# Per-tile layer-one residual and layernorm statistics on the Vector engine, without the spacer writes, in the hand-synchronised two-layer GNN kernel

A Trainium2 kernel in raw Bass, reviewed for correctness before it was run.

## The reference

~~~python
import numpy as np
import jax
import jax.numpy as jnp
def _softmax(x, axis=-1):
    return jax.nn.softmax(x, axis=axis)
def _gelu(x):
    return jax.nn.gelu(x, approximate=True)
def _silu(x):
    return jax.nn.silu(x)
def _sigmoid(x):
    return jax.nn.sigmoid(x)
def _layernorm(x, axis=-1, eps=1e-05):
    m = jnp.mean(x, axis=axis, keepdims=True)
    v = jnp.var(x, axis=axis, keepdims=True)
    return (x - m) / jnp.sqrt(v + eps)
def _scatter_add(tgt, idx, src, axis=0):
    return tgt.at[idx].add(src)
def _segment_sum(src, seg, n):
    return jax.ops.segment_sum(src, seg, n)
kernel_name = 'mk_adj_preln_d2_adj_r2_13f6dd'
def setup_inputs(seed: int=0):
    np.random.seed(seed)
    _w = jnp.asarray
    def _rec_inputs():
        import jax
        import jax.numpy as jnp
        _gk = jax.random.key(seed)
        x = 0.5 + 0.2887 * jax.random.normal(jax.random.fold_in(_gk, 1), (2048, 512), jnp.float32)
        _a = jax.random.bernoulli(jax.random.fold_in(_gk, 2), 0.0078125, (2048, 2048))
        _a = jnp.logical_or(_a, jnp.swapaxes(_a, -1, -2))
        _a = jnp.logical_or(_a, jnp.eye(2048, dtype=bool))
        _af = _a.astype(jnp.float32)
        _af = _af * jax.random.uniform(jax.random.fold_in(_gk, 3), (2048, 2048), jnp.float32, 0.05, 1)
        adj = _af
        return (x, adj)
    x, adj = _rec_inputs()
    def _L0_gnn_setup():
        import jax, jax.numpy as jnp
        import numpy as np
        NBITS = 4
        N_NODES = 4096
        IN_F = 512
        OUT_F = 512
        def _act_quant(x, alpha, b):
            n = float(2 ** b - 1)
            xd = x / alpha
            xc = jnp.minimum(xd, 1.0)
            xq = jnp.round(xc * n) / n
            return xq * alpha
        def _weight_quant(w, alpha, b):
            n = float(2 ** b - 1)
            wd = w / alpha
            wc = jnp.clip(wd, -1.0, 1.0)
            wq = jnp.round(jnp.abs(wc) * n) / n * jnp.sign(wc)
            return wq * alpha
        key = jax.random.key(seed)
        k1, k2, k3 = jax.random.split(key, 3)
        stdv = 1.0 / np.sqrt(OUT_F)
        inp = {'input': jax.random.uniform(k1, (N_NODES, IN_F), dtype=jnp.float32), 'adj': jax.random.uniform(k2, (N_NODES, N_NODES), dtype=jnp.float32), 'adj_scaling_factor': jnp.float32(2.0), 'weight': jax.random.uniform(k3, (IN_F, OUT_F), minval=-stdv, maxval=stdv, dtype=jnp.float32), 'wgt_alpha': jnp.float32(3.0), 'act_alpha': jnp.float32(1.0), 'act_alpha2': jnp.float32(1.0)}
        return inp
    _L0_gnn_all = _L0_gnn_setup()
    _L0_gnn_in = {k: v for k, v in _L0_gnn_all.items() if k in ('adj_scaling_factor', 'weight', 'wgt_alpha', 'act_alpha', 'act_alpha2')}
    del _L0_gnn_all
    def _L1_gnn_setup():
        import jax, jax.numpy as jnp
        import numpy as np
        N = 4096
        D = 512
        def adjacent_mat(adj):
            adj = adj + jnp.eye(adj.shape[0], dtype=adj.dtype)
            deg = jnp.sum(adj, axis=1)
            dinv = jnp.where(deg > 0, deg ** (-0.5), 0.0).astype(adj.dtype)
            return dinv[:, None] * adj * dinv[None, :]
        key = jax.random.key(seed)
        k1, k2 = jax.random.split(key)
        x = jax.random.normal(k1, (N, D), dtype=jnp.float32)
        Coefficient2 = 1e-08 * jnp.ones((N, N), dtype=jnp.float32)
        A = jax.random.uniform(k2, (N, N), dtype=jnp.float32)
        return {'x': x, 'Coefficient2': Coefficient2, 'A': A}
    _L1_gnn_all = _L1_gnn_setup()
    _L1_gnn_in = {k: v for k, v in _L1_gnn_all.items() if k in ()}
    del _L1_gnn_all
    return {'x': x, 'adj': adj, 'L0_gnn_adj_scaling_factor': _L0_gnn_in['adj_scaling_factor'], 'L0_gnn_weight': _L0_gnn_in['weight'], 'L0_gnn_wgt_alpha': _L0_gnn_in['wgt_alpha'], 'L0_gnn_act_alpha': _L0_gnn_in['act_alpha'], 'L0_gnn_act_alpha2': _L0_gnn_in['act_alpha2']}
def reference(x, adj, L0_gnn_adj_scaling_factor, L0_gnn_weight, L0_gnn_wgt_alpha, L0_gnn_act_alpha, L0_gnn_act_alpha2):
    import jax
    import jax.numpy as jnp
    def _L0_gnn_ref(input, adj, adj_scaling_factor, weight, wgt_alpha, act_alpha, act_alpha2):
        import jax, jax.numpy as jnp
        import numpy as np
        NBITS = 4
        N_NODES = 4096
        IN_F = 512
        OUT_F = 512
        def _act_quant(x, alpha, b):
            n = float(2 ** b - 1)
            xd = x / alpha
            xc = jnp.minimum(xd, 1.0)
            xq = jnp.round(xc * n) / n
            return xq * alpha
        def _weight_quant(w, alpha, b):
            n = float(2 ** b - 1)
            wd = w / alpha
            wc = jnp.clip(wd, -1.0, 1.0)
            wq = jnp.round(jnp.abs(wc) * n) / n * jnp.sign(wc)
            return wq * alpha
        bit = NBITS
        wb = bit - 1
        mean = jax.lax.stop_gradient(jnp.mean(weight))
        std = jax.lax.stop_gradient(jnp.std(weight, ddof=1))
        w_norm = (weight - mean) / std
        weight_q = _weight_quant(w_norm, wgt_alpha, wb)
        x = _act_quant(input, act_alpha, bit)
        wgt_delta = wgt_alpha / (2 ** (bit - 1) - 1)
        act_delta = act_alpha / (2 ** bit - 1)
        support = jnp.matmul(x / act_delta, weight_q / wgt_delta)
        support = support * act_delta * wgt_delta
        support = jax.nn.relu(support)
        support_q = _act_quant(support, act_alpha2, bit)
        support_delta = act_alpha2 / (2 ** bit - 1)
        output = jnp.matmul(adj / adj_scaling_factor, support_q / support_delta)
        return output * adj_scaling_factor * support_delta
    def _L1_gnn_ref(x, Coefficient2, A):
        import jax, jax.numpy as jnp
        import numpy as np
        N = 4096
        D = 512
        def adjacent_mat(adj):
            adj = adj + jnp.eye(adj.shape[0], dtype=adj.dtype)
            deg = jnp.sum(adj, axis=1)
            dinv = jnp.where(deg > 0, deg ** (-0.5), 0.0).astype(adj.dtype)
            return dinv[:, None] * adj * dinv[None, :]
        A_c = jax.lax.stop_gradient(A)
        adj = adjacent_mat((A_c + A_c.T) * 0.5)
        y = Coefficient2 @ adj
        y = y @ x
        return y
    h = jnp.maximum(_layernorm(x, axis=-1), 0.0)
    x = x + _L0_gnn_ref(h, adj, L0_gnn_adj_scaling_factor, L0_gnn_weight, L0_gnn_wgt_alpha, L0_gnn_act_alpha, L0_gnn_act_alpha2)
    h = jnp.maximum(_layernorm(x, axis=-1), 0.0)
    x = x + _L1_gnn_ref(h, adj, adj)
    return x
_drawn_inputs = setup_inputs
def setup_inputs(seed=0):
    import zlib
    import numpy as np
    out = dict(_drawn_inputs(seed))
    spreads = {}
    factors = {}
    for name, (base, spread) in spreads.items():
        noise = np.random.default_rng([zlib.crc32(name.encode()), seed]).standard_normal(out[name].shape)
        drawn = base * np.exp(spread * noise) if base else spread * noise
        out[name] = jnp.asarray(drawn.astype(out[name].dtype))
    for name, factor in factors.items():
        out[name] = (out[name] * factor).astype(out[name].dtype)
    return out
~~~

## The kernel before

This version failed with a data race:

~~~text
RaceCondition: Single-core race (core 0)
WRITE(pause) without proper synchronization with prior op WRITE(pause) which is DVE instruction #242, but this WRITE is only synchronized with DVE instructions through #241.
Prior Instruction I-1346 : DVE Memset wait:S[chain]>=75 out=[dt.float32@pause_set:[[1, 128], [1, 1]]] mode=Const constant=0 
Current Instruction I-1348 : DVE Memset out=[dt.float32@pause_set:[[1, 128], [1, 1]]] mode=Const constant=0  update:S[chain]++1
~~~

~~~python
import numpy as np
import concourse.bass as bass
from concourse import mybir
from contextlib import ExitStack
P = 128
N = 2048
D = 512
T = N // P
KD = D // P
W = N // 2
B = W // P
UNITS = 2 * T
PAIR = 2 * N
RING = 6
EARLY = 6
ACT_LEVELS = 2 ** 4 - 1
WGT_LEVELS = 2 ** 3 - 1
SA = 256.0
SG = 256.0
SZ = 32.0
GROUPS = (0, 2, 6, 10, T)
LATE_GROUPS = (0, 13, 15, T)
MAGIC = 1.5 * 2.0 ** 23
EPS = 1e-5
ACT_COPIES = 4
def gnn_kernel(nc, x, adj, adj_scale, weight, wgt_alpha, act_alpha, act_alpha2, out):
    f32, f16 = mybir.dt.float32, mybir.dt.float16
    ALU, ACT = mybir.AluOpType, mybir.ActivationFunctionType
    ds = bass.ds
    ctx = ExitStack()
    with ctx:
        def sb(name, cols, dt=f32):
            return ctx.enter_context(nc.sbuf_tensor(name, [P, cols], dt))
        def pb(name, cols, dt=f32):
            return ctx.enter_context(nc.psum_tensor(name, [P, cols], dt))
        def sem(name):
            return ctx.enter_context(nc.semaphore(name))
        at = sb("at", T * PAIR, f16)
        feat = sb("feat", T * D)
        featp = feat[:, :].bitcast(f16)
        small = sb("small", T * D, f16)
        a_in = sb("a_in", 4 * W)
        zp = a_in[:, :].bitcast(f16)
        split = sb("split", 2 * 2 * W, f16)
        splitf = split[:, :].bitcast(f32)
        tmp = sb("tmp", 2 * D)
        junk = tmp[:, 0:D].bitcast(f16)
        ident = sb("ident", P, f16)
        ident32 = sb("ident32", P)
        mean_of = sb("mean_of", P)
        scal = sb("scal", 4)
        rec = sb("rec", 4)
        cst = sb("cst", 8)
        c_act, c_sup, c_out, c_wgt = cst[:, 0:1], cst[:, 1:2], cst[:, 2:3], cst[:, 3:4]
        pos_magic, b_wgt = cst[:, 4:5], cst[:, 5:6]
        st = sb("st", 8 * 6)
        mv = sb("mv", T * 2)
        mv3 = mv[:, :].rearrange("p (t two) -> p t two", two=2)
        pause = sb("pause", 1)
        var = sb("var", 2 * T)
        inv = sb("inv", 2 * T)
        nt1 = sb("nt1", 2 * T)
        nt2 = sb("nt2", 2 * T)
        rowsum = sb("rowsum", UNITS)
        mask = sb("mask", T)
        rd = sb("rd", T)
        shift = sb("shift", T)
        cz = sb("cz", T)
        wstat = sb("wstat", 4)
        def late(tile, off, cols, dt):
            v = at[:, tile * PAIR + off:tile * PAIR + off + cols * (2 if dt == f32 else 1)]
            return v.bitcast(f32) if dt == f32 else v
        acc = late(15, 0, N, f32)
        w_raw = late(14, 0, KD * D, f32)
        w_int = late(13, 0, KD * D, f16)
        hq = [late(13, 2048 + 1024 * k, 2 * D, f16) for k in range(2)]
        xq = [late(12, 2048 * k, 2 * D, f32) for k in range(2)]
        sq = [late(11, 2048 * k, 2 * D, f32) for k in range(2)]
        hT = [late(10, 1024 * k, 2 * D, f16) for k in range(2)]
        ps_a = pb("ps_a", 2 * D)
        ps_b = pb("ps_b", 2 * D)
        ps_p = pb("ps_p", 2 * D)
        ps_h = pb("ps_h", D)
        ps_m = pb("ps_m", D)
        BANK = [ps_a[:, 0:D], ps_a[:, D:2 * D], ps_b[:, 0:D], ps_b[:, D:2 * D], ps_h[:, :], ps_m[:, :],
                ps_p[:, 0:D], ps_p[:, D:2 * D]]
        def turn_bank(u):
            return ps_a if u < EARLY or u % 2 == 0 else ps_b
        def turn_before(u):
            return u if u <= EARLY else u - 1
        hT_ps_bank = [ps_h[:, :].bitcast(f16), ps_m[:, :].bitcast(f16)]
        def sup_bank(t):
            return ps_b[:, (t % 2) * D:(t % 2 + 1) * D]
        def l0_bank(r):
            return ps_p[:, (r % 2) * D:(r % 2 + 1) * D]
        scal_in = sem("scal_in")
        w_in = [sem("w_in0"), sem("w_in1")]
        x_in = [sem(f"x_in{n}") for n in range(T // 2)]
        a_arr = [sem(f"a_arr{k}") for k in range(RING)]
        s_arr = [sem(f"s_arr{k}") for k in range(4)]
        x1_stored = [sem(f"x1_stored{t}") for t in range(T)]
        x1_back = [sem(f"x1_back{k}") for k in range(4)]
        out_stored = sem("out_stored")
        consts = sem("consts")
        chain = sem("chain")
        magic_set = sem("magic_set")
        var_ready = sem("var_ready")
        sd_ready = sem("sd_ready")
        wst_ready = sem("wst_ready")
        wst_ps = sem("wst_ps")
        w_scaled = sem("w_scaled")
        w_ready = sem("w_ready")
        c_wgt_ready = sem("c_wgt_ready")
        shift_ready = sem("shift_ready")
        xn_ready = sem("xn_ready")
        xq_ready = sem("xq_ready")
        hq_ready = sem("hq_ready")
        hT_ps = sem("hT_ps")
        hT_ready = sem("hT_ready")
        hT_moved = sem("hT_moved")
        sup_ps = sem("sup_ps")
        sup_out = sem("sup_out")
        sup_clamped = sem("sup_clamped")
        sq_ready = sem("sq_ready")
        turned = sem("turned")
        rs_done = sem("rs_done")
        athi = sem("athi")
        atlo = sem("atlo")
        acc_done = sem("acc_done")
        col_ps = sem("col_ps")
        prod_done = sem("prod_done")
        x1_ready = sem("x1_ready")
        gt_ready = sem("gt_ready")
        ghi = sem("ghi")
        g_ready = sem("g_ready")
        sum_ready = sem("sum_ready")
        shi = sem("shi")
        slo = sem("slo")
        half_used = sem("half_used")
        z_ps = sem("z_ps")
        zhi = sem("zhi")
        z_ready = sem("z_ready")
        y_done = sem("y_done")
        y_out = sem("y_out")
        block = ctx.enter_context(nc.Block())
        x_tiles = x.rearrange("(t p) d -> p t d", p=P)
        out_tiles = out.rearrange("(t p) d -> p t d", p=P)
        feat3 = feat[:, :].rearrange("p (t d) -> p t d", d=D)
        at4 = at[:, :].rearrange("p (r two i) -> p r two i", two=2, i=N)
        def unit_in(u):
            k = u % RING
            return a_in[:, k * W:(k + 1) * W] if k < 4 else splitf[:, (k - 4) * W:(k - 3) * W]
        SLOT = (2, 3, 0, 1)
        def sum_in(v):
            k = SLOT[v % 4]
            return a_in[:, k * W:(k + 1) * W]
        def used(v):
            return v - v // T + 1
        def part(k, lo):
            return split[:, (2 * k + lo) * W:(2 * k + lo + 1) * W]
        def at_half(r, lo, h):
            return at[:, r * PAIR + lo * N + h * W:r * PAIR + lo * N + (h + 1) * W]
        def at_block(r, lo, j):
            return at[:, ds(r * PAIR + lo * N + j * P, P)]
        def at_across(h, lo, j):
            return at4[:, B * h:B * (h + 1), lo, j * P:(j + 1) * P]
        def g_part(t, lo):
            return featp[:, ds(t * 2 * D + lo * D, D)]
        def z_part(j, lo):
            if j < B:
                return small[:, (2 * j + lo) * D:(2 * j + lo + 1) * D]
            return zp[:, (2 * (j - B) + lo) * D:(2 * (j - B) + lo + 1) * D]
        def arrivals(u):
            return 16 * (u // RING + 1)
        @block.sync
        def _(sp):
            for h in range(2):
                sp.dma_start(w_raw[:, 2 * h * D:2 * (h + 1) * D].rearrange("p (k d) -> p k d", d=D),
                             weight.rearrange("(k p) d -> p k d", p=P)[:, 2 * h:2 * h + 2, :]).then_inc(w_in[h], 16)
            for n in range(T // 2):
                sp.dma_start(feat3[:, 2 * n:2 * n + 2, :], x_tiles[:, 2 * n:2 * n + 2, :]).then_inc(x_in[n], 16)
            def rows(u):
                sp.dma_start(unit_in(u), adj[(u // 2) * P:(u // 2 + 1) * P, (u % 2) * W:(u % 2 + 1) * W])\
                  .then_inc(a_arr[u % RING], 16)
            def rows_again(u):
                sp.wait_ge(turned, u - RING + 1)
                sp.wait_ge(rs_done, u - RING + 1)
                sp.wait_ge(acc_done, u - RING + 1)
                rows(u)
            def store_x1(t):
                sp.wait_ge(x1_ready, t + 1)
                sp.dma_start(out_tiles[:, t:t + 1, :], feat3[:, t:t + 1, :]).then_inc(x1_stored[t], 16)
            def sums(v):
                h, j = v // T, v % T
                sp.dma_start(sum_in(v), adj[j * P:(j + 1) * P, h * W:(h + 1) * W]).then_inc(s_arr[v % 4], 16)
            def first_sums(v, last_user):
                sp.wait_ge(turned, last_user + 1)
                sp.wait_ge(rs_done, last_user + 1)
                sp.wait_ge(acc_done, last_user + 1)
                sums(v)
            for u in range(RING):
                rows(u)
            for u in range(RING, 2 * RING):
                rows_again(u)
            for r in range(10):
                rows_again(2 * r + 2 * RING)
                rows_again(2 * r + 2 * RING + 1)
                store_x1(r)
            first_sums(0, 26)
            first_sums(1, 27)
            store_x1(10)
            store_x1(11)
            first_sums(2, 30)
            first_sums(3, 31)
            store_x1(12)
            for v in range(4, UNITS):
                if v in (4, 5, 6):
                    store_x1(v + 9)
                sp.wait_ge(slo, v - 3)
                sums(v)
            sp.wait_ge(z_ps, 2 * B)
            for k in range(4):
                for t in range(4 * k, 4 * k + 4):
                    sp.wait_ge(x1_stored[t], 16)
                sp.dma_start(feat3[:, 4 * k:4 * k + 4, :], out_tiles[:, 4 * k:4 * k + 4, :]).then_inc(x1_back[k], 16)
            for t in range(T):
                sp.wait_ge(y_out, t + 1)
                sp.dma_start(out_tiles[:, t:t + 1, :], feat3[:, t:t + 1, :]).then_inc(out_stored, 16)
            sp.wait_ge(out_stored, 16 * T)
        @block.gpsimd
        def _(pool):
            nc.gpsimd.memset(mean_of[:, :], 1.0 / P).then_inc(consts, 1)
            nc.gpsimd.memset(ident32[:, :], 0.0).then_inc(consts, 1)
            pool.wait_ge(consts, 2)
            nc.gpsimd.affine_select(out=ident32[:, :], in_=ident32[:, :], compare_op=ALU.not_equal, fill=1.0,
                                    base=0, pattern=[[-1, P]], channel_multiplier=1).then_inc(consts, 1)
            pool.wait_ge(consts, 3)
            nc.gpsimd.tensor_copy(ident[:, :], ident32[:, :]).then_inc(consts, 1)
            def rows_out(n):
                pool.wait_ge(xq_ready, n + 1)
                if n >= 2:
                    pool.wait_ge(hT_ps, n - 1)
                nc.gpsimd.tensor_scalar(hq[n % 2], xq[n % 2], -MAGIC, 1.0, ALU.add, ALU.mult).then_inc(hq_ready, 1)
            def support_out(m):
                pool.wait_ge(sup_clamped, m + 1)
                nc.gpsimd.tensor_scalar(small[:, 2 * m * D:2 * (m + 1) * D], sq[m % 2], -MAGIC, 1.0,
                                        ALU.add, ALU.mult).then_inc(sq_ready, 1)
            def accumulate(u):
                half = acc[:, (u % 2) * W:(u % 2 + 1) * W]
                pool.wait_ge(a_arr[u % RING], arrivals(u))
                if u < 2:
                    nc.gpsimd.tensor_scalar(half, unit_in(u), 0.0, 1.0, ALU.add, ALU.mult).then_inc(acc_done, 1)
                else:
                    pool.wait_ge(acc_done, u - 1)
                    nc.gpsimd.tensor_tensor(half, half, unit_in(u), ALU.add).then_inc(acc_done, 1)
            for n in range(T // 2):
                rows_out(n)
                if n >= 3:
                    support_out(n - 3)
            for m in range(T // 2 - 3, T // 2):
                support_out(m)
            for u in range(UNITS):
                accumulate(u)
        @block.scalar
        def _(act):
            for n, v in enumerate((adj_scale, wgt_alpha, act_alpha, act_alpha2)):
                act.dma_start(scal[:, n:n + 1], v.partition_broadcast(P)).then_inc(scal_in, 16)
            def root(n, a, b):
                act.wait_ge(var_ready, n)
                nc.scalar.activation(nt1[:, a:b], var[:, a:b], ACT.Sqrt).then_inc(sd_ready, 1)
            def row_sum(u):
                act.wait_ge(a_arr[u % RING], arrivals(u))
                if u:
                    act.wait_ge(rs_done, u)
                nc.scalar.activation(junk, unit_in(u), ACT.Copy, accum_out=rowsum[:, u:u + 1]).then_inc(rs_done, 1)
            def hi_turned(u):
                act.wait_ge(turned, u + 1)
                nc.scalar.activation(at_half(u // 2, 0, u % 2), turn_bank(u)[:, :], ACT.Copy, scale=SA)\
                  .then_inc(athi, 1)
            def normalise(n):
                if 2 * n in GROUPS:
                    act.wait_ge(shift_ready, GROUPS.index(2 * n) + 1)
                if n >= 2:
                    act.wait_ge(hq_ready, n - 1)
                for t in (2 * n, 2 * n + 1):
                    last = nc.scalar.activation(xq[n % 2][:, (t % 2) * D:(t % 2 + 1) * D], feat[:, t * D:(t + 1) * D],
                                                ACT.Relu, bias=shift[:, t:t + 1], scale=rd[:, t:t + 1])
                last.then_inc(xn_ready, 1)
            def copy_transposes(m):
                act.wait_ge(hT_ps, m + 1)
                if m >= 2:
                    act.wait_ge(sup_ps, 2 * (m - 1))
                nc.scalar.activation(hT[m % 2], hT_ps_bank[m % 2], ACT.Copy).then_inc(hT_ready, 1)
            def scale_support(m):
                for t in (2 * m, 2 * m + 1):
                    act.wait_ge(sup_ps, t + 1)
                    if m >= 2:
                        act.wait_ge(sq_ready, m - 1)
                    nc.scalar.activation(sq[m % 2][:, (t % 2) * D:(t % 2 + 1) * D], sup_bank(t), ACT.Identity,
                                         bias=pos_magic, scale=c_sup).then_inc(sup_out, 1)
            def group_root(g):
                root(g + 1, GROUPS[g] + (g > 0), GROUPS[g + 1] + 1)
            act.wait_ge(magic_set, 1)
            group_root(0)
            normalise(0)
            act.wait_ge(c_wgt_ready, 1)
            for h in range(2):
                half = w_raw[:, 2 * h * D:2 * (h + 1) * D]
                nc.scalar.activation(half, half, ACT.Identity, bias=b_wgt, scale=c_wgt).then_inc(w_scaled, 1)
                if h == 0:
                    group_root(1)
            copy_transposes(0)
            normalise(1)
            normalise(2)
            group_root(2)
            copy_transposes(1)
            scale_support(0)
            normalise(3)
            hi_turned(0)
            copy_transposes(2)
            scale_support(1)
            normalise(4)
            group_root(3)
            hi_turned(1)
            copy_transposes(3)
            scale_support(2)
            normalise(5)
            hi_turned(2)
            scale_support(3)
            normalise(6)
            hi_turned(3)
            scale_support(4)
            normalise(7)
            hi_turned(4)
            scale_support(5)
            hi_turned(5)
            scale_support(6)
            scale_support(7)
            for u in range(EARLY):
                row_sum(u)
            for u in range(EARLY, UNITS):
                row_sum(u)
                if u == UNITS - 2:
                    act.wait_ge(col_ps, 1)
                hi_turned(u)
            def late_root(g):
                root(5 + g, 0 if g == 0 else T + LATE_GROUPS[g], T + LATE_GROUPS[g + 1])
            def g_hi(t):
                act.wait_ge(x1_stored[t], 16)
                act.wait_ge(gt_ready, t + 1)
                nc.scalar.activation(g_part(t, 0), tmp[:, (t % 2) * D:(t % 2 + 1) * D], ACT.Relu).then_inc(ghi, 1)
            def sum_hi(v):
                act.wait_ge(sum_ready, v + 1)
                if v >= 2 and (v - 2) % T == T - 1:
                    act.wait_ge(z_ps, B * ((v - 2) // T + 1))
                elif v >= 2:
                    act.wait_ge(half_used, used(v - 2))
                nc.scalar.activation(part(v % 2, 0), sum_in(v), ACT.Copy).then_inc(shi, 1)
            def z_hi(t):
                act.wait_ge(z_ps, t + 1)
                nc.scalar.activation(z_part(t, 0), BANK[t % B], ACT.Copy, scale=cz[:, t:t + 1]).then_inc(zhi, 1)
            late_root(0)
            act.wait_ge(acc_done, UNITS)
            sum_hi(0)
            g_hi(0)
            sum_hi(1)
            for t in range(1, T):
                if t == LATE_GROUPS[1]:
                    late_root(1)
                if t == LATE_GROUPS[2]:
                    late_root(2)
                g_hi(t)
                if t + 1 < T:
                    sum_hi(t + 1)
            sum_hi(T)
            sum_hi(T + 1)
            for t in range(B):
                z_hi(t)
            for v in range(T + 2, UNITS):
                sum_hi(v)
            for t in range(B, T):
                z_hi(t)
        @block.vector
        def _(dve):
            count = [0]
            def link(ins, fill=None):
                ins.then_inc(chain, 1)
                count[0] += 1
                if fill:
                    fill()
                dve.wait_ge(chain, count[0])
            def newton(n, a, b, fill=()):
                fill = list(fill) + [None] * (5 - len(fill))
                s = (lambda t: t[:, a:b])
                dve.wait_ge(sd_ready, n)
                link(nc.vector.reciprocal(s(inv), s(nt1)), fill[0])
                link(nc.vector.tensor_tensor(s(nt2), s(inv), s(inv), ALU.mult), fill[1])
                link(nc.vector.tensor_tensor(s(nt2), s(nt2), s(var), ALU.mult), fill[2])
                link(nc.vector.tensor_scalar(s(nt2), s(nt2), -0.5, 1.5, ALU.mult, ALU.add), fill[3])
                link(nc.vector.tensor_tensor(s(inv), s(inv), s(nt2), ALU.mult), fill[4])
            nc.vector.memset(pos_magic, MAGIC).then_inc(magic_set, 1)
            def stats(t):
                return st[:, 24 + 6 * (t % 4):30 + 6 * (t % 4)]
            def bn(t):
                if t % 2 == 0:
                    dve.wait_ge(x_in[t // 2], 16)
                return nc.vector.bn_stats(stats(t), feat[:, t * D:(t + 1) * D])
            def aggr(n, fill=None):
                for t in (2 * n, 2 * n + 1):
                    last = nc.vector.bn_aggr(mv[:, 2 * t:2 * t + 2], stats(t))
                link(last, fill)
            def group_var(a, b):
                nc.vector.tensor_scalar(var[:, a + 1:b + 1], mv3[:, a:b, 1], EPS, None, ALU.add).then_inc(var_ready, 1)
            def group_scale(n, a, b, fill=()):
                skip = 1 if a else 0
                newton(n, a + skip, b + 1, fill[:5])
                link(nc.vector.tensor_scalar(rd[:, a:b], inv[:, a + 1:b + 1], c_act, None, ALU.mult),
                     fill[5] if len(fill) > 5 else None)
                nc.vector.scalar_tensor_tensor(shift[:, a:b], mv3[:, a:b, 0], -1.0, rd[:, a:b],
                                               ALU.mult, ALU.mult).then_inc(shift_ready, 1)
            def quantise(n):
                dve.wait_ge(xn_ready, n + 1)
                nc.vector.tensor_scalar(xq[n % 2], xq[n % 2], float(ACT_LEVELS), MAGIC, ALU.min, ALU.add)\
                  .then_inc(xq_ready, 1)
            def copy_transposes(m):
                dve.wait_ge(hT_ps, m + 1)
                dve.wait_ge(sup_ps, 2 * (m - 1))
                nc.vector.tensor_copy(hT[m % 2], hT_ps_bank[m % 2]).then_inc(hT_moved, 1)
            def clip_support(m):
                dve.wait_ge(sup_out, 2 * m + 2)
                nc.vector.tensor_scalar(sq[m % 2], sq[m % 2], MAGIC, MAGIC + ACT_LEVELS, ALU.max, ALU.min)\
                  .then_inc(sup_clamped, 1)
            def round_weights(h):
                half = w_raw[:, 2 * h * D:2 * (h + 1) * D]
                dve.wait_ge(w_scaled, h + 1)
                return nc.vector.tensor_scalar(half, half, MAGIC, MAGIC + WGT_LEVELS, ALU.add, ALU.min)
            def weights_out(h):
                nc.vector.tensor_scalar(w_int[:, 2 * h * D:2 * (h + 1) * D], w_raw[:, 2 * h * D:2 * (h + 1) * D],
                                        MAGIC - WGT_LEVELS, -MAGIC, ALU.max, ALU.add).then_inc(w_ready, 1)
            def lo_turned(u):
                dve.wait_ge(athi, u + 1)
                nc.vector.scalar_tensor_tensor(at_half(u // 2, 1, u % 2), turn_bank(u)[:, :], SA,
                                               at_half(u // 2, 0, u % 2), ALU.mult, ALU.subtract).then_inc(atlo, 1)
            for k in range(KD):
                if k % 2 == 0:
                    dve.wait_ge(w_in[k // 2], 16)
                last = nc.vector.bn_stats(st[:, 6 * k:6 * k + 6], w_raw[:, k * D:(k + 1) * D])
            link(last)
            nc.vector.bn_aggr(wstat[:, 0:2], st[:, 0:6 * KD]).then_inc(wst_ready, 1)
            bn(0)
            dve.wait_ge(wst_ready, 1)
            dve.wait_ge(wst_ps, 1)
            link(nc.vector.tensor_tensor(wstat[:, 2:3], wstat[:, 0:1], ps_m[:, 0:1], ALU.subtract))
            nc.vector.scalar_tensor_tensor(wstat[:, 3:4], wstat[:, 2:3], wstat[:, 2:3], wstat[:, 1:2],
                                           ALU.mult, ALU.add).then_inc(wst_ready, 1)
            link(bn(1))
            aggr(0)
            dve.wait_ge(wst_ps, 2)
            nc.vector.tensor_scalar(var[:, 0:1], ps_m[:, 1:2], float(D * D) / float(D * D - 1), None, ALU.mult)
            group_var(GROUPS[0], GROUPS[1])
            dve.wait_ge(scal_in, 64)
            link(nc.vector.reciprocal(rec[:, :], scal[:, :]), lambda: bn(2))
            def scales():
                nc.vector.tensor_scalar(c_act, rec[:, 2:3], float(ACT_LEVELS), None, ALU.mult)
                nc.vector.tensor_scalar(c_sup, scal[:, 2:3], scal[:, 1:2], 1.0 / WGT_LEVELS, ALU.mult, ALU.mult)
                nc.vector.tensor_scalar(c_out, rec[:, 0:1], scal[:, 0:1], scal[:, 3:4], ALU.mult, ALU.mult)
            def more_scales():
                nc.vector.tensor_scalar(c_sup, c_sup, rec[:, 3:4], None, ALU.mult)
                nc.vector.tensor_scalar(c_out, c_out, 1.0 / (ACT_LEVELS * SA), None, ALU.mult)
            def weights_scale():
                nc.vector.tensor_scalar(c_wgt, inv[:, 0:1], rec[:, 1:2], float(WGT_LEVELS), ALU.mult, ALU.mult)
            group_scale(1, GROUPS[0], GROUPS[1], [scales, None, more_scales, None, None, weights_scale])
            link(bn(3))
            nc.vector.tensor_scalar(b_wgt, ps_m[:, 0:1], c_wgt, -1.0, ALU.mult, ALU.mult).then_inc(c_wgt_ready, 1)
            aggr(1, lambda: bn(4))
            link(bn(5))
            aggr(2)
            group_var(GROUPS[1], GROUPS[2])
            quantise(0)
            group_scale(2, GROUPS[1], GROUPS[2], [lambda: round_weights(0), lambda: round_weights(1)])
            weights_out(0)
            weights_out(1)
            bn(6)
            link(bn(7))
            quantise(1)
            aggr(3, lambda: bn(8))
            link(bn(9))
            aggr(4)
            group_var(GROUPS[2], GROUPS[3])
            quantise(2)
            group_scale(3, GROUPS[2], GROUPS[3], [lambda: bn(10), None, lambda: bn(11)])
            clip_support(0)
            aggr(5, lambda: bn(12))
            link(bn(13))
            quantise(3)
            aggr(6, lambda: bn(14))
            link(bn(15))
            aggr(7)
            group_var(GROUPS[3], GROUPS[4])
            lo_turned(0)
            clip_support(1)
            quantise(4)
            group_scale(4, GROUPS[3], GROUPS[4])
            lo_turned(1)
            for n in range(ACT_COPIES + 1, T // 2):
                clip_support(n - 3)
                quantise(n)
                copy_transposes(n - 1)
                lo_turned(n - 3)
            copy_transposes(T // 2 - 1)
            clip_support(5)
            lo_turned(5)
            clip_support(6)
            clip_support(7)
            def x1_tile(r):
                dve.wait_ge(prod_done, r + 1)
                xr = feat[:, r * D:(r + 1) * D]
                nc.vector.scalar_tensor_tensor(xr, l0_bank(r), c_out, xr, ALU.mult, ALU.add).then_inc(x1_ready, 1)
                dve.wait_ge(x1_ready, r + 1)
                nc.vector.memset(pause[:, :], 0.0)
                link(nc.vector.bn_stats(stats(r), xr))
                nc.vector.memset(pause[:, :], 0.0)
                nc.vector.bn_aggr(mv[:, 2 * r:2 * r + 2], stats(r))
            for r in range(12):
                lo_turned(2 * r + EARLY)
                x1_tile(r)
                lo_turned(2 * r + EARLY + 1)
            def late_var(g):
                a, b = LATE_GROUPS[g], LATE_GROUPS[g + 1]
                link(nc.vector.memset(pause[:, :], 0.0))
                nc.vector.tensor_scalar(var[:, T + a:T + b], mv3[:, a:b, 1], EPS, None, ALU.add).then_inc(var_ready, 1)
            def late_scale(g):
                a, b = LATE_GROUPS[g], LATE_GROUPS[g + 1]
                newton(5 + g, 0 if g == 0 else T + a, T + b)
                if g == 0:
                    link(nc.vector.tensor_tensor(inv[:, 0:T], inv[:, 0:T], mask[:, :], ALU.mult))
                    nc.vector.tensor_scalar(cz[:, :], inv[:, 0:T], 0.5 * SZ / (SA * SG), None, ALU.mult)
                link(nc.vector.scalar_tensor_tensor(rd[:, a:b], inv[:, T + a:T + b], SG, inv[:, a:b],
                                                    ALU.mult, ALU.mult))
            x1_tile(12)
            lo_turned(30)
            lo_turned(31)
            rs3 = rowsum[:, :].rearrange("p (t two) -> p t two", two=2)
            dve.wait_ge(rs_done, UNITS)
            dve.wait_ge(col_ps, 1)
            link(nc.vector.tensor_tensor(nt2[:, 0:T], rs3[:, :, 0], rs3[:, :, 1], ALU.add))
            link(nc.vector.tensor_scalar(nt2[:, 0:T], nt2[:, 0:T], 0.5, 1.0, ALU.mult, ALU.add))
            link(nc.vector.scalar_tensor_tensor(nt2[:, 0:T], ps_m[:, 0:T], 0.5 * P, nt2[:, 0:T],
                                                ALU.mult, ALU.add))
            link(nc.vector.tensor_scalar(mask[:, :], nt2[:, 0:T], 0.0, None, ALU.is_gt))
            nc.vector.tensor_scalar(var[:, 0:T], nt2[:, 0:T], 1e-30, None, ALU.max)
            late_var(0)
            late_scale(0)
            def g_tile(t):
                if t >= 2:
                    dve.wait_ge(g_ready, t - 1)
                nc.vector.tensor_scalar(tmp[:, (t % 2) * D:(t % 2 + 1) * D], feat[:, t * D:(t + 1) * D],
                                        mv3[:, t, 0:1], rd[:, t:t + 1], ALU.subtract, ALU.mult).then_inc(gt_ready, 1)
            def g_low(t):
                dve.wait_ge(ghi, t + 1)
                nc.vector.scalar_tensor_tensor(g_part(t, 1), tmp[:, (t % 2) * D:(t % 2 + 1) * D], 0.0, g_part(t, 0),
                                               ALU.max, ALU.subtract).then_inc(g_ready, 1)
            def sum_unit(v):
                h, j = v // T, v % T
                u = sum_in(v)
                u3 = u.rearrange("p (t i) -> p t i", i=P)
                dve.wait_ge(s_arr[v % 4], 16 * (v // 4 + 1))
                link(nc.vector.scalar_tensor_tensor(u3, u3, SA, at_across(h, 0, j), ALU.mult, ALU.add))
                last = nc.vector.tensor_tensor(u3, u3, at_across(h, 1, j), ALU.add)
                if j // B == h:
                    link(last)
                    diag = u[:, (j % B) * P:(j % B + 1) * P]
                    last = nc.vector.scalar_tensor_tensor(diag, ident[:, :], 2 * SA, diag, ALU.mult, ALU.add)
                last.then_inc(sum_ready, 1)
            def sum_lo(v):
                dve.wait_ge(shi, v + 1)
                nc.vector.tensor_tensor(part(v % 2, 1), sum_in(v), part(v % 2, 0), ALU.subtract).then_inc(slo, 1)
            def z_lo(t):
                dve.wait_ge(zhi, t + 1)
                nc.vector.scalar_tensor_tensor(z_part(t, 1), BANK[t % B], cz[:, t:t + 1], z_part(t, 0),
                                               ALU.mult, ALU.subtract).then_inc(z_ready, 1)
            sum_unit(0)
            g_tile(0)
            sum_lo(0)
            g_low(0)
            sum_unit(1)
            x1_tile(13)
            g_tile(1)
            sum_lo(1)
            g_low(1)
            sum_unit(2)
            g_tile(2)
            x1_tile(14)
            late_var(1)
            g_low(2)
            g_tile(3)
            sum_lo(2)
            g_low(3)
            late_scale(1)
            sum_unit(3)
            x1_tile(15)
            late_var(2)
            g_tile(4)
            sum_lo(3)
            g_low(4)
            late_scale(2)
            for v in range(4, T):
                sum_unit(v)
                if v + 1 < T:
                    g_tile(v + 1)
                sum_lo(v)
                if v + 1 < T:
                    g_low(v + 1)
            sum_unit(T)
            sum_unit(T + 1)
            sum_lo(T)
            sum_lo(T + 1)
            for t in range(B):
                z_lo(t)
            sum_unit(T + 2)
            for v in range(T + 2, UNITS):
                if v + 1 < UNITS:
                    sum_unit(v + 1)
                sum_lo(v)
            for t in range(B, T):
                z_lo(t)
            for t in range(T):
                dve.wait_ge(y_done, t + 1)
                dve.wait_ge(x1_back[t // 4], 16)
                xr = feat[:, t * D:(t + 1) * D]
                nc.vector.scalar_tensor_tensor(xr, BANK[t % 2], 1.0 / (SA * SZ), xr, ALU.mult, ALU.add)\
                  .then_inc(y_out, 1)
        @block.tensor
        def _(pe):
            pe.wait_ge(consts, 4)
            for n, col in enumerate((0, 3)):
                pe.wait_ge(wst_ready, n + 1)
                nc.tensor.matmul(ps_m[:, n:n + 1], mean_of[:, :], wstat[:, col:col + 1], start=True, stop=True)\
                  .then_inc(wst_ps, 1)
            def keep_warm(products):
                for _ in range(products):
                    nc.tensor.matmul(ps_p[:, D:D + P], mean_of[:, :], mean_of[:, :], start=True, stop=True)
            def wait_copied(m):
                if m < ACT_COPIES:
                    pe.wait_ge(hT_ready, m + 1)
                else:
                    pe.wait_ge(hT_moved, m - ACT_COPIES + 1)
            def support(m):
                wait_copied(m)
                for t in (2 * m, 2 * m + 1):
                    if t >= 2:
                        pe.wait_ge(sup_out, t - 1)
                    for k in range(KD):
                        last = nc.tensor.matmul(sup_bank(t), hT[m % 2][:, ((t % 2) * KD + k) * P:((t % 2) * KD + k + 1) * P],
                                                w_int[:, k * D:(k + 1) * D], start=(k == 0), stop=(k == KD - 1))
                    last.then_inc(sup_ps, 1)
            def transpose_rows(n):
                pe.wait_ge(hq_ready, n + 1)
                if n == 1:
                    pe.wait_ge(c_wgt_ready, 1)
                if n >= 2:
                    wait_copied(n - 2)
                for k in range(2 * KD):
                    last = nc.tensor.transpose(hT_ps_bank[n % 2][:, k * P:(k + 1) * P], hq[n % 2][:, k * P:(k + 1) * P],
                                               ident[:, :])
                last.then_inc(hT_ps, 1)
            def turn(u):
                pe.wait_ge(a_arr[u % RING], arrivals(u))
                if turn_before(u):
                    pe.wait_ge(atlo, turn_before(u))
                if u == EARLY + 1:
                    pe.wait_ge(sup_out, T)
                for k in range(B):
                    last = nc.tensor.transpose(turn_bank(u)[:, k * P:(k + 1) * P], unit_in(u)[:, k * P:(k + 1) * P],
                                               ident32[:, :])
                last.then_inc(turned, 1)
            def layer0(r, js):
                if js[0] == 0:
                    if r >= 2:
                        pe.wait_ge(x1_ready, r - 1)
                    pe.wait_ge(atlo, 2 * r + 2)
                for j in js:
                    if r == 0 and j % 2 == 0:
                        pe.wait_ge(sq_ready, j // 2 + 1)
                    for lo in range(2):
                        last = nc.tensor.matmul(l0_bank(r), at_block(r, lo, j), small[:, j * D:(j + 1) * D],
                                                start=(j == 0 and lo == 0), stop=(j == T - 1 and lo == 1))
                if js[-1] == T - 1:
                    last.then_inc(prod_done, 1)
            keep_warm(26)
            transpose_rows(0)
            keep_warm(8)
            pe.wait_ge(w_ready, 2)
            support(0)
            transpose_rows(1)
            keep_warm(3)
            support(1)
            turn(0)
            transpose_rows(2)
            keep_warm(3)
            support(2)
            turn(1)
            transpose_rows(3)
            keep_warm(2)
            support(3)
            turn(2)
            transpose_rows(4)
            support(4)
            turn(3)
            layer0(0, [0, 1])
            transpose_rows(5)
            support(5)
            turn(4)
            layer0(0, [2, 3])
            transpose_rows(6)
            support(6)
            turn(5)
            layer0(0, [4, 5])
            transpose_rows(7)
            support(7)
            layer0(0, [6, 7])
            layer0(0, [8, 9])
            layer0(0, [10, 11])
            layer0(0, [12, 13])
            layer0(0, [14, 15])
            turn(EARLY)
            layer0(1, list(range(B)))
            turn(EARLY + 1)
            layer0(1, list(range(B, T)))
            for r in range(2, 14):
                turn(2 * r + EARLY - 2)
                layer0(r, list(range(B)))
                turn(2 * r + EARLY - 1)
                if r == 13:
                    pe.wait_ge(acc_done, UNITS)
                    for k in range(T):
                        last = nc.tensor.matmul(ps_m[:, k:k + 1], acc[:, k * P:(k + 1) * P], mean_of[:, 0:1],
                                                start=True, stop=True)
                    last.then_inc(col_ps, 1)
                layer0(r, list(range(B, T)))
            layer0(14, list(range(T)))
            layer0(15, list(range(T)))
            def second(h, first, k, j, v):
                pe.wait_ge(slo, v + 1)
                if h == 0:
                    pe.wait_ge(g_ready, j + 1)
                for t in range(B):
                    if first:
                        if h == 0:
                            if t == 0:
                                pe.wait_ge(atlo, UNITS)
                            if t >= 6:
                                pe.wait_ge(x1_ready, t + 9)
                        else:
                            pe.wait_ge(z_ready, t + 1)
                    for lo, g_lo in ((0, 0), (0, 1), (1, 0)):
                        last = nc.tensor.matmul(BANK[t], part(k, lo)[:, t * P:(t + 1) * P], g_part(j, g_lo),
                                                start=(first and lo + g_lo == 0), stop=False)
                last.then_inc(half_used, 1)
            def second_last(h, k, j, v):
                pe.wait_ge(slo, v + 1)
                if h == 0:
                    pe.wait_ge(g_ready, j + 1)
                for t in range(B):
                    for lo, g_lo in ((0, 0), (0, 1), (1, 0)):
                        last = nc.tensor.matmul(BANK[t], part(k, lo)[:, t * P:(t + 1) * P], g_part(j, g_lo),
                                                start=False, stop=(lo == 1))
                    last.then_inc(z_ps, 1)
            def sweep(h):
                v = T * h
                second(h, True, 0, 0, v)
                second(h, False, 1, 1, v + 1)
                with pe.Fori(1, T // 2 - 1) as c:
                    for k in range(2):
                        second(h, False, k, 2 * c + k, v + 2 * c + k)
                second(h, False, 0, T - 2, v + T - 2)
                second_last(h, 1, T - 1, v + T - 1)
            sweep(0)
            sweep(1)
            def third(c, n, first):
                t = 2 * c + n
                if first:
                    pe.wait_ge(z_ready, B + n + 1)
                else:
                    pe.wait_ge(y_out, t - 1)
                for j in range(T):
                    if first and j >= B:
                        pe.wait_ge(z_ready, j + 1)
                    for lo, z_lo in ((0, 0), (0, 1), (1, 0)):
                        last = nc.tensor.matmul(BANK[n], at_block(t, lo, j), z_part(j, z_lo),
                                                start=(j == 0 and lo + z_lo == 0), stop=(j == T - 1 and lo == 1))
                last.then_inc(y_done, 1)
            third(0, 0, True)
            third(0, 1, True)
            with pe.Fori(1, T // 2) as c:
                for n in range(2):
                    third(c, n, False)
_INS = ["x", "adj", "L0_gnn_adj_scaling_factor", "L0_gnn_weight", "L0_gnn_wgt_alpha", "L0_gnn_act_alpha",
        "L0_gnn_act_alpha2"]
def kernel(**inputs):
    import concourse.bacc as bacc
    from concourse.bass_utils import run_bass_kernel_spmd
    nc = bacc.Bacc("TRN2", target_bir_lowering=False, num_devices=1)
    arrays, args = {}, []
    for name in _INS:
        a = np.ascontiguousarray(inputs[name])
        if a.ndim == 0:
            a = a.reshape(1)
        arrays[f"in_{name}"] = a
        args.append(nc.dram_tensor(f"in_{name}", a.shape, mybir.dt.from_np(a.dtype), kind="ExternalInput").ap())
    args.append(nc.dram_tensor("out_0", (N, D), mybir.dt.float32, kind="ExternalOutput").ap())
    gnn_kernel(nc, *args)
    r = run_bass_kernel_spmd(nc, [arrays], core_ids=[0])
    return r.results[0]["out_0"]
~~~

## The change

The kernel runs a quantised graph layer and a normalised-adjacency graph layer on 2048 nodes, with every engine ordered by hand-placed semaphores. `x1_tile(r)` adds the first layer's product to the residual, then takes that tile's `bn_stats` and `bn_aggr` for the second layernorm. The edit drops the two writes to the one-column `pause` tile, because the wait on `x1_ready` and the `chain` link already order the three steps. `late_var` keeps its own linked `pause` write, which makes the last `bn_aggr` complete before its variance is read.

~~~diff
--- before.py
+++ after.py
@@ -516,11 +516,9 @@
                 dve.wait_ge(prod_done, r + 1)
                 xr = feat[:, r * D:(r + 1) * D]
                 nc.vector.scalar_tensor_tensor(xr, l0_bank(r), c_out, xr, ALU.mult, ALU.add).then_inc(x1_ready, 1)
                 dve.wait_ge(x1_ready, r + 1)
-                nc.vector.memset(pause[:, :], 0.0)
                 link(nc.vector.bn_stats(stats(r), xr))
-                nc.vector.memset(pause[:, :], 0.0)
                 nc.vector.bn_aggr(mv[:, 2 * r:2 * r + 2], stats(r))
             for r in range(12):
                 lo_turned(2 * r + EARLY)
                 x1_tile(r)
~~~

## The check

The check is the build for the chip, then a run in the instruction-level simulator with its race detector on. The run must end, and the outputs must be finite and agree with the reference within bounds. The ways it can end:

A. it passes
B. a data race: two accesses to the same memory (SBUF, PSUM or DRAM) that nothing orders, a PSUM bank conflict among them
C. a semaphore race: a wait that different increments can meet, or an increment or clear that is not ordered with a wait and can change what the wait sees
D. deadlock or hang: instructions wait on each other for ever, whether the build finds the cycle, the simulator stops, or the run times out
E. NaN or inf turns up in an output or on the way
F. wrong values: finite, but they differ from the reference by more than the check allows
G. a read of memory that was never written or still holds another tile's data, or an access out of bounds
H. the build refuses the kernel: no space, an operand or instruction that the hardware rules do not allow, or a check of the builder such as low-precision accumulation
I. the chip stops the program with an error

## The review, before the run

**The changed lines.** The product is followed by `dve.wait_ge(x1_ready, r + 1)`, so `bn_stats` reads a finished `xr`. `link(nc.vector.bn_stats(stats(r), xr))` waits on `chain` before `bn_aggr` reads `stats(r)`. The Trainium skill, "VectorE: DVE Perf Modes", says the drain alone does not make a same-engine read-after-write safe and that a semaphore does. Both steps have one.

`bn_aggr` carries no increment. Its readers come after `link(nc.vector.memset(pause[:, :], 0.0))` in `late_var`. The earlier race message counts an instruction as ordered "through" a DVE number, so that link covers the preceding `bn_aggr`.

**The reported race.** The pair was the second `pause` write of `x1_tile(14)` and the write in `late_var(1)`. Only the three `late_var` writes remain, and each is linked. This is closed.

**Safe by reading:**
- `stats(r)` rotates over four slots, with a linked `bn_stats` between uses.
- `var_ready` and `sd_ready` each total 7 (4 groups plus 3 late groups).
- `sums(v)` for v = 0..3 reuses slots 2, 3, 0, 1 after units 26, 27, 30, 31; later loads wait on `slo`.
- `split` becomes `part(...)` only after `acc_done` reaches `UNITS` and ACT has passed `hi_turned(31)`.
- PSUM banks 0–3 are handed over by `atlo >= UNITS`. `ps_m` is read by DVE before `slo` reaches 1.
- Shapes, dtypes and the build are unchanged from a version that reached the simulator.

**Least trusted: the start of the second layer, just past the old stopping point.** The earlier run stopped at `late_var(1)`, so nothing after it on DVE has been exercised.

DVE order is `sum_unit(2)`, `g_tile(2)`, `x1_tile(14)`, `late_var(1)`, `g_low(2)`, `g_tile(3)`, `sum_lo(2)`, `g_low(3)`, `late_scale(1)`, `sum_unit(3)`, `x1_tile(15)`.

1. DVE at `g_low(2)` executes `dve.wait_ge(ghi, t + 1)`, so it needs `ghi >= 3`, which is `g_hi(2)`.
2. ACT order is `sum_hi(0)`, `g_hi(0)`, `sum_hi(1)`, `g_hi(1)`, `sum_hi(2)`, `g_hi(2)`. So `sum_hi(2)` must finish first. It executes `act.wait_ge(half_used, used(v - 2))`, and `used(0)` is 1.
3. The first `half_used` increment is on the last matmul of `second(0, True, 0, 0, 0)`. Inside it, `if t >= 6: pe.wait_ge(x1_ready, t + 9)` asks for 15 at t = 6 and 16 at t = 7. Banks 6 and 7 are `ps_p`, so the wait is needed.
4. `x1_ready` is 15 after `x1_tile(14)`. The sixteenth increment comes from `x1_tile(15)`, which is behind `g_low(2)` on DVE.

The cycle is DVE → ACT → PE → DVE, and no wait in it can be met another way. SP stops too: `store_x1(15)` waits for `x1_ready >= 16`. Pool has finished its work.

Two further knots follow even if that one were cut:
- ACT runs `sum_hi(3)` before `g_hi(3)`. It needs `sum_ready >= 4`, and `sum_unit(3)` is behind DVE's `g_low(3)`, which waits for `g_hi(3)`.
- `late_scale(1)` waits for `sd_ready >= 6`. ACT issues `late_root(1)` only at `t == LATE_GROUPS[1]`, which is t = 13, after `g_hi(12)` needs `gt_ready >= 13`. DVE has issued four `g_tile` calls by then.

The ACT loop places the late roots by tile index, while DVE interleaves tiles 13 to 15 near units 1 to 3. The two schedules do not agree.

**Could something fire first?** Between `late_var(1)` and the stall there remain one linked memset, one `tensor_scalar` into `var[:, 29:31]` (the earlier root read only columns 0 to 28), and PE's products into banks 0 to 6. `chain`, `slo`, `g_ready`, `atlo` and `x1_ready` order all of these. Numerics are never reached.

Chances: A 2%, B 4%, C 1%, D 90%, E 0.5%, F 1%, G 0.5%, H 0.5%, I 0.5%.

Forecast: D

## The result

The version deadlocked.

~~~text
DeadlockException: Deadlock detected!
simulate(): machine quiescent with 22 timeline(s) still parked — deadlock:
  core 0 I-1322: parked on SemWait { wait: SyncWait { sync_type: semaphore, id: 172, ant_name: Some("ghi"), wait_mode: sem_ge_imm, wait_value: Some(3), wait_reg: None }, receive_overhead_ns: 7 }
  core 0 I-1324: parked on DeviceAcquire { device: Engine { engine: DVE, component: WAIT_STAGE }, role: OTHER, parts: DeviceParts { mask: 65535, mode: 0 } }
  core 0 I-1326: parked on DeviceAcquire { device: Engine { engine: DVE, component: WAIT_STAGE }, role: OTHER, parts: DeviceParts { mask: 65535, mode: 0 } }
  core 0 I-1328: parked on DeviceAcquire { device: Engine { engine: DVE, component: WAIT_STAGE }, role: OTHER, parts: DeviceParts { mask: 65535, mode: 0 } }
  core 0 I-1330: parked on DeviceAcquire { device: Engine { engine: DVE, component: WAIT_STAGE }, role: OTHER, parts: DeviceParts { mask: 65535, mode: 0 } }
  core 0 I-1332: parked on DeviceAcquire { device: Engine { engine: DVE, component: WAIT_STAGE }, role: OTHER, parts: DeviceParts { mask: 65535, mode: 0 } }
  core 0 I-1334: parked on DeviceAcquire { device: Engine { engine: DVE, component: WAIT_STAGE }, role: OTHER, parts: DeviceParts { mask: 65535, mode: 0 } }
  core 0 I-1336: parked on DeviceAcquire { device: Engine { engine: DVE, component: WAIT_STAGE }, role: OTHER, parts: DeviceParts { mask: 65535, mode: 0 } }
  core 0 I-1338: parked on DeviceAcquire { device: Engine { engine: DVE, component: WAIT_STAGE }, role: OTHER, parts: DeviceParts { mask: 65535, mode: 0 } }
  core 0 I-223: parked on SemWait { wait: SyncWait { sync_type: semaphore, id: 170, ant_name: Some("x1_ready"), wait_mode: sem_ge_imm, wait_value: Some(16), wait_reg: None }, receive_overhead_ns: 0 }
  core 0 I-2820: parked on DeviceAcquire { device: Engine { engine: PE, component: WAIT_STAGE }, role: OTHER, parts: DeviceParts { mask: 65535, mode: 0 } }
  core 0 I-2820: parked on SemWait { wait: SyncWait { sync_type: semaphore, id: 170, ant_name: Some("x1_ready"), wait_mode: sem_ge_imm, wait_value: Some(16), wait_reg: None }, receive_overhead_ns: 29 }
  core 0 I-2821: parked on DeviceAcquire { device: Engine { engine: PE, component: WAIT_STAGE }, role: OTHER, parts: DeviceParts { mask: 65535, mode: 0 } }
  core 0 I-2822: parked on DeviceAcquire { device: Engine { engine: PE, component: WAIT_STAGE }, role: OTHER, parts: DeviceParts { mask: 65535, mode: 0 } }
  core 0 I-2824: parked on DeviceAcquire { device: Engine { engine: PE, component: WAIT_STAGE }, role: OTHER, parts: DeviceParts { mask: 65535, mode: 0 } }
[cut]
~~~

## The repair

A later version passed the same check. Against the failing version:

~~~diff
--- before.py
+++ after.py
@@ -364,14 +364,15 @@
             sum_hi(0)
             g_hi(0)
             sum_hi(1)
-            for t in range(1, T):
-                if t == LATE_GROUPS[1]:
-                    late_root(1)
-                if t == LATE_GROUPS[2]:
+            g_hi(1)
+            g_hi(2)
+            late_root(1)
+            for v in range(2, T):
+                sum_hi(v)
+                if v + 1 < T:
+                    g_hi(v + 1)
+                if v == 2:
                     late_root(2)
-                g_hi(t)
-                if t + 1 < T:
-                    sum_hi(t + 1)
             sum_hi(T)
             sum_hi(T + 1)
             for t in range(B):
@@ -592,12 +593,12 @@
             late_var(1)
             g_low(2)
             g_tile(3)
+            x1_tile(15)
+            late_var(2)
             sum_lo(2)
             g_low(3)
             late_scale(1)
             sum_unit(3)
-            x1_tile(15)
-            late_var(2)
             g_tile(4)
             sum_lo(3)
             g_low(4)
~~~

## Which parts matter

Each of these was run through the same check:

- only the part of the repair at lines 367 to 374 (from `for t in range(1, T):`) of the failing version: deadlocked, as before
- only the part of the repair at lines 595 to 595 (from `sum_lo(2)`) of the failing version: deadlocked, as before
- only the part of the repair at lines 599 to 600 (from `x1_tile(15)`) of the failing version: deadlocked, as before
- the repair without its part at lines 367 to 374 (from `for t in range(1, T):`) of the failing version: deadlocked, as before
- the repair without its part at lines 595 to 595 (from `sum_lo(2)`) of the failing version: deadlocked, as before

## Why

The deadlock comes from two hand-written instruction orders that disagree. They are DVE's order around tiles 2, 3 and 15, and ACT's loop `for t in range(1, T):`. Each engine runs its own list in order.

**Orders in the failing version**
- DVE: `sum_unit(2)`, `g_tile(2)`, `x1_tile(14)`, `late_var(1)`, `g_low(2)`, `g_tile(3)`, `sum_lo(2)`, `g_low(3)`, `late_scale(1)`, `sum_unit(3)`, `x1_tile(15)`.
- ACT: `sum_hi(0)`, `g_hi(0)`, `sum_hi(1)`, `g_hi(1)`, `sum_hi(2)`, `g_hi(2)`, `sum_hi(3)`, `g_hi(3)`.
- PE: the first `second(...)` has its only `half_used` increment after its loop over t. At t = 7 that loop executes `pe.wait_ge(x1_ready, t + 9)`, which asks for 16.

**The cycle**
- DVE stands at `g_low(2)` and waits for `ghi` >= 3. The third increment is ACT's `g_hi(2)`.
- On ACT, `sum_hi(2)` comes before `g_hi(2)`. It waits for `half_used` >= `used(0)` = 1.
- PE cannot give that increment before `x1_ready` reaches 16.
- The sixteenth `x1_ready` is in `x1_tile(15)`, which comes after `g_low(2)` on DVE.

The message shows the DVE wait (`ghi`, 3) and the PE wait (I-2820, `x1_ready`, 16). I-223 also waits for `x1_ready` 16, and SP's `store_x1(15)` is the wait that fits. ACT's own line is not among those printed; its place follows from the code.

**The edit did not create this.** It only removed `pause` writes. The earlier race was at `chain` >= 75. Counting `link` calls, 75 is the one in `x1_tile(14)`, so that run stopped at `late_var(1)`, just before `g_low(2)`. With the race gone, the simulator reached the cycle. The repair does not touch the removed writes, and that version passes.

**The repair**
- The ACT part (lines 367 to 374) puts `g_hi(2)` ahead of `sum_hi(2)`, so `g_low(2)` can pass. It also puts `g_hi(3)` ahead of `sum_hi(3)`, and moves `late_root(1)` and `late_root(2)` from t = 13 and 15 to where `late_scale(1)` and `late_scale(2)` need them.
- The insertion at line 595 puts `x1_tile(15)` and `late_var(2)` ahead of `sum_lo(2)`. `sum_lo(2)` waits for `shi` >= 3, which is `sum_hi(2)`, which needs `half_used`, which needs `x1_ready` 16.
- The deletion at lines 599 to 600 removes the old copy. Together with line 595 it is a move.

**What the runs decide**
- The ACT part alone still deadlocks. By the code, DVE then passes `g_low(2)` and stops at `sum_lo(2)`, with `x1_tile(15)` behind it.
- Both DVE parts without the ACT part deadlock, because `x1_tile(15)` is still behind `g_low(2)`. Line 595 alone fails for the same reason.
- The run without line 595, and the run of lines 599 to 600 alone, contain no `x1_tile(15)` at all. `x1_ready` can never reach 16 there, so they say little about position; the run of the ACT part alone is the better evidence.

So, of this repair, the ACT reorder and the earlier `x1_tile(15)` are both needed. They cure the cycle rather than silence the check: no wait is weakened.

**Not settled.** The waits at which the partial runs stopped are not printed. Both copies of `x1_tile(15)` were present only in the run of line 595 alone, which by the code stops before it reaches either. Keeping both with the ACT part in place was not run; by the code the second copy comes after `sum_lo(2)`, when PE has already written second-layer products into that tile's bank (`BANK[7]`), so it would add those to the tile. The pieces within the ACT part were not run separately.

## On a chip

Yes by the code: these are ordinary semaphore waits on in-order engine streams, so the same cycle would stall a chip. The Trainium skill, "Debugging Trainium Hangs", lists an unsatisfiable set of semaphore waits as a cause of hangs, which end in `NRT_TIMEOUT` or status 1204. It was not run on a chip.

## The review in hindsight

The review was right in both the letter and the cause. The deciding step was to note that the earlier run had stopped at `late_var(1)`, then to lay out DVE's and ACT's orders past that point. It evaluated `used(0)` as 1 and `t + 9` as 16. The message shows just the DVE and PE waits it predicted, and its note on `store_x1(15)` fits I-223.

Its two further knots, `sum_hi(3)` before `g_hi(3)` and `late_root(1)` at t = 13, both hold by the code, and the ACT part of the repair removes both.

One gap is real. It did not name the knot that remains when only ACT is reordered: `sum_lo(2)` needs `sum_hi(2)`, hence `x1_tile(15)`, which DVE issues later. The run of the ACT part alone deadlocked. Asking of `sum_lo(2)` the question asked of `g_low(2)` would have shown that reordering ACT alone would not be enough.

## What to carry to other kernels

When an edit clears a fault that stopped an earlier run, the code after that stopping point is still untested, so trace it as new code. For each wait in a hand-ordered stream, follow the increment it needs through the other engines, and check that the chain never returns to an instruction placed later in the waiter's own stream. After cutting one edge, repeat the check for the next wait: here the repair changed both ACT's order and DVE's order, and neither of its changes alone was enough.
